# A change to a kernel

A Trainium2 kernel in raw Bass for eight cores. Each change is traced through the code before it is run; then its result is given, and at the end why.

## The inputs

The reference program's inputs, by name, type and shape, before any split over the cores:

~~~text
x: float32 [32, 128, 160]
ctx_2048: float32 [32, 128, 256]
L0_xattn_a1_wq: float32 [160, 1280]
L0_xattn_a1_wk: float32 [160, 1280]
L0_xattn_a1_wv: float32 [160, 1280]
L0_xattn_a1_wo: float32 [1280, 160]
L0_xattn_a1_bo: float32 [160]
L0_xattn_a2_wq: float32 [160, 1280]
L0_xattn_a2_wk: float32 [256, 1280]
L0_xattn_a2_wv: float32 [256, 1280]
L0_xattn_a2_wo: float32 [1280, 160]
L0_xattn_a2_bo: float32 [160]
L0_xattn_ff_w1: float32 [160, 1280]
L0_xattn_ff_b1: float32 [1280]
L0_xattn_ff_w2: float32 [640, 160]
L0_xattn_ff_b2: float32 [160]
L0_xattn_ln1_g: float32 [160]
L0_xattn_ln1_b: float32 [160]
L0_xattn_ln2_g: float32 [160]
L0_xattn_ln2_b: float32 [160]
L0_xattn_ln3_g: float32 [160]
L0_xattn_ln3_b: float32 [160]
L1_xattn_Wq: float32 [160, 160]
L1_xattn_Wk: float32 [160, 256]
L1_xattn_Wv: float32 [160, 256]
L1_xattn_Wk_ip: float32 [160, 256]
L1_xattn_Wv_ip: float32 [160, 256]
L1_xattn_Wo: float32 [160, 160]
L1_xattn_bo: float32 [160]
~~~

## The kernel

This version passes the check below. Parts that the changes do not touch are left out, as marked.

~~~python
from contextlib import ExitStack
import concourse.bass as bass
from concourse import mybir
F32 = mybir.dt.float32
F32R = mybir.dt.float32r
ACT = mybir.ActivationFunctionType
ALU = mybir.AluOpType
AX = mybir.AxisListType
CORES = 8
P = 128
B, N, C = 32 // CORES, 128, 160
T = B * N
CR = C - P
CTX = 256
KC = CTX // P
HEADS, DH = 20, 64
INNER = HEADS * DH
PAIRS = HEADS // 2
FF = 4 * C
FT = FF // P
EPS = 1e-5
SCALE = float(DH) ** -0.5
VCH = 512
VCHUNKS = -(-INNER // VCH)
H1, D1 = 20, 8
TEXT = 77
IP = N - TEXT
SCALE1 = float(D1) ** -0.5
QH = 32 // D1
Q1 = H1 // QH
W1 = B * Q1
SEGS = [(0, TEXT), (TEXT, N)]
GROUP_W = 2
OGROUPS = -(-Q1 // GROUP_W)
UNITS = 2 * PAIRS
DUOS = PAIRS // 2
K_AHEAD = 2
V_LATE = {(0, 1): (1, 0), (0, 2): (1, 1), (0, 3): (2, 0), (0, 4): (2, 1), (1, 2): (2, 0), (1, 3): (2, 1)}
KV_AHEAD = 2
WARM_UP = 12
ROUNDS = W1 // 2
LAG1_T, LAG1_V = 2, 3
SPLIT_ROUNDS = tuple(r for r in range(ROUNDS) if (2 * r + 1) % Q1 == 0)
QGROUP = VCH // P
GROUPS = W1 // QGROUP
QGROUPS = [(0, 4), (4, 8), (8, 10), (10, 12), (12, 16), (16, 20)]
QSLOTS = 16
K_STACKS = 2
HALF = INNER // 2
SLOTS = 8
def weight_chunks():
    order = [("k1", 0, 256), ("q1", 0, 256), ("v1", 0, 512), ("k1", 256, HALF), ("q1", 256, HALF), ("v1", 512, 1024),
             ("k1", HALF, INNER), ("q1", HALF, INNER), ("v1", 1024, INNER)]
    for name in ("k2", "v2", "q2", "w1"):
        order += [(name, 0, HALF), (name, HALF, INNER)]
    chunks = []
    for name, c0, c1 in order:
        for part in ((0, 1) if name in ("k2", "v2") else ("main", "rest")):
            chunks.append((name, part, c0, c1))
    return chunks
CHUNKS = weight_chunks()
EARLY = 12
LAYER_1 = 18
CONST_AT = 26
DVE_EARLY = 2
POOL_FIRST = 10
DVE_SPLITS = {0: (10, 11), 10: range(30, 34)}
ACT_SPLITS = {0: (12, 13), 2: (16, 17), 4: (20, 21), 6: (24, 25), 8: (28, 29)}
ACT_LATE = {0: (14, 15), 2: (18, 19), 4: (22, 23), 6: (26, 27)}
LOWS_BEHIND = {1: range(10, 14), 2: range(14, 16), 3: range(16, 18), 5: range(18, 22), 7: range(22, 26), 9: range(26, 30), 11: range(30, 34)}
HT = T // 2
KEYS_AT = {(0, FT - 2): (2,), (0, FT - 1): (3,), (1, 0): (4,)}
PARTS = [(0, 0, B), (1, 0, B), (2, 0, B // 2), (2, B // 2, B)]
def bank_tiles(first, own):
    return [("kv", b) for b in range(first, B, 2)] + [(own, h, t) for h in range(2) for t in range(FT)]
def places(tiles):
    return {t: i for i, t in enumerate(tiles)}
A_AT, B_AT = places(bank_tiles(0, "gate")), places(bank_tiles(1, "value"))
V_AT = places([(0, 0, b) for b in range(B)] + [(a, c, 2 * j + i) for (a, _), (c, j) in V_LATE.items() for i in range(2)])
AHEAD = [(c, b) for c in range(2) for b in range(B)]
def v_slot(a, c):
    return (a + c) % 2
def build(nc, x_d, ctx_d, weights_d, rests_d, wo1, wo2, w2, b1_cols, rows, l1_kv, l1_wq, l1_wo, ident_d, mask_d, spread_d, out_d):
    es = ExitStack()
    with es:
        def sb(name, shape, dt=F32):
            return es.enter_context(nc.sbuf_tensor(name, shape, dt))
        def sem(name):
            return es.enter_context(nc.semaphore(name))
# ... lines 90 to 114 left out
        n_hi = sb("n_hi", [P, T], F32R)
        n_lo = sb("n_lo", [P, T], F32R)
        n_rest = sb("n_rest", [P, T], F32R)
# ... lines 118 to 120 left out
        V = sb("V", [P, 2, B, VCH])
# ... lines 122 to 132 left out
        EXT = C + 2 * CR
# ... lines 134 to 142 left out
        UNIT = Q1 * P
# ... lines 144 to 171 left out
        pAB, pS01 = (es.enter_context(nc.psum_tensor(n, [P, 1024], F32)) for n in ("pAB", "pS01"))
        pA, pB, pS0, pS1 = (pair[:, i * 512:(i + 1) * 512] for pair in (pAB, pS01) for i in range(2))
        pT_, pO, pY0, pY1 = (es.enter_context(nc.psum_tensor(n, [P, 512], F32)) for n in ("pT_", "pO", "pY0", "pY1"))
# ... lines 175 to 181 left out
        norm_banks = [(pT_, pO)] * 3 + [(pY0, pY1)]
# ... lines 183 to 191 left out
        def yout(b):
            return pY[b // 2][:, (b % 2) * C:(b % 2) * C + C]
        qa_full, qa_done, ka_full, ka_done, projected = (
            sem(n) for n in ("qa_full", "qa_done", "ka_full", "ka_done", "projected"))
# ... lines 196 to 199 left out
        x_in = [sem(f"x_in{i}") for i in range(2)]
        stage_in = [sem(f"stage_in{i}") for i in range(SLOTS)]
        hi_done = [sem(f"hi_done{i}") for i in range(SLOTS)]
        lo_done = [sem(f"lo_done{i}") for i in range(SLOTS)]
        pool_const = sem("pool_const")
        stats_done, mv_ready, var_eps, rstd_ready, centred, scaled, ext_ready, nT_full, nhi_done, nlo_done, n_ready = (
            sem(n) for n in ("stats_done", "mv_ready", "var_eps", "rstd_ready", "centred", "scaled", "ext_ready", "nT_full",
                             "nhi_done", "nlo_done", "n_ready"))
# ... lines 208 to 223 left out
        def slot(i):
            name, part, c0, c1 = CHUNKS[i]
            k = i % SLOTS
            return staging[0:3 * CR if part == "rest" else P, k * HALF:k * HALF + c1 - c0]
        def hi_part(i):
            name, part, c0, c1 = CHUNKS[i]
            if part == "rest":
                return split[name][2][:, c0:c1]
            return split[name][0][:, c0:c1] if part == "main" else split[name][0][:, part, c0:c1]
        def lo_operands(i):
            name, part, c0, c1 = CHUNKS[i]
            if part == "rest":
                rest = split[name][2][2 * CR:3 * CR, c0:c1]
                return rest, slot(i)[2 * CR:3 * CR, :], rest.bitcast(F32)
            lo = split[name][1][:, c0:c1] if part == "main" else split[name][1][:, part, c0:c1]
            return lo, slot(i), hi_part(i).bitcast(F32)
        @block.sync
        def _(sp_eng):
            def load(i):
                name, part, c0, c1 = CHUNKS[i]
                if i >= SLOTS:
                    sp_eng.wait_ge(lo_done[i % SLOTS], i // SLOTS)
                if part == "rest":
                    source = rests_d[name][:, c0:c1]
                else:
                    k0 = 0 if part == "main" else part * P
                    source = weights_d[name][k0:k0 + P, c0:c1]
                sp_eng.dma_start(slot(i), source).then_inc(stage_in[i % SLOTS], 16)
            for i in range(2):
                sp_eng.dma_start(xc[:, 2 * i:2 * i + 2, :],
                                 x_d[2 * i:2 * i + 2].rearrange("b p c -> p b c")).then_inc(x_in[i], 16)
            sp_eng.wait_ge(x_in[0], 16)
            for i in range(EARLY):
                load(i)
            sp_eng.dma_start(ctx_raw, ctx_d.rearrange("b p d -> p b d")).then_inc(ctx_in, 16)
            for i in range(EARLY, LAYER_1):
                load(i)
            sp_eng.dma_start(wo[0][:, :, :], wo1.rearrange("(t p) n -> p t n", p=P)).then_inc(wA_in, 16)
            sp_eng.dma_start(row[:, :, :], rows[2:10].unsqueeze(0).broadcast_to([P, 8, C])).then_inc(rows_in, 16)
            for i in range(LAYER_1, len(CHUNKS)):
                load(i)
                if i == CONST_AT:
                    sp_eng.dma_start(mask[:, :], mask_d).then_inc(const_in, 16)
                    sp_eng.dma_start(spread[:, :, :], spread_d).then_inc(const_in, 16)
                    sp_eng.dma_start(b1c[:, :], b1_cols).then_inc(const_in, 16)
                    sp_eng.dma_start(kv_w1[:, :], l1_kv[1]).then_inc(kv1_in, 16)
                if CHUNKS[i][0] == "k2" and i + 1 < len(CHUNKS) and CHUNKS[i + 1][0] == "v2":
                    sp_eng.dma_start(wo[1][:, :, :], wo2.rearrange("(t p) n -> p t n", p=P)).then_inc(wB_in, 16)
            sp_eng.wait_ge(y_full, 1)
            sp_eng.dma_start(wo[0][:, 0:FT, :], w2.rearrange("(t p) n -> p t n", p=P)).then_inc(wA_in, 16)
            sp_eng.dma_start(kv_w0, l1_kv[0]).then_inc(wA_in, 16)
            for k in range(SLOTS):
                sp_eng.wait_ge(lo_done[k], len(range(k, len(CHUNKS), SLOTS)))
            sp_eng.dma_start(wo3, l1_wo.rearrange("k p n -> p k n")).then_inc(wo3_in, 16)
            sp_eng.wait_ge(y_full, 2)
            sp_eng.dma_start(wq_main, l1_wq[0:P]).then_inc(wB_in, 16)
            sp_eng.dma_start(rest1[:, :], l1_wq[P:C]).then_inc(wB_in, 16)
            for b in range(B):
                sp_eng.wait_ge(x3_done, b + 1)
                sp_eng.dma_start(out_d[b], xc[:, b, :]).then_inc(stored, 16)
            sp_eng.wait_ge(stored, 16 * B)
        @block.gpsimd
        def _(pool):
# ... lines 287 to 289 left out
            pool.memset(ones[:, :], 1.0).then_inc(pool_const, 1)
            pool.wait_ge(pool_const, 4)
            def low(i):
                pool.wait_ge(hi_done[i % SLOTS], i // SLOTS + 1)
                rest = CHUNKS[i][1] == "rest"
                if rest:
                    pool.wait_ge(lo_done[(i - 1) % SLOTS], (i - 1) // SLOTS + 1)
                lo, values, hi = lo_operands(i)
                pool.tensor_tensor(lo, values, hi, ALU.subtract).then_inc(lo_done[i % SLOTS], 1)
                if rest:
                    pool.wait_ge(lo_done[i % SLOTS], i // SLOTS + 1)
            def root(k):
                n, b0, b1 = PARTS[k]
                pool.wait_ge(mv_ready, B * n + b1)
                pool.tensor_tensor(rstd[:, 0, b0:b1], mv[:, b0:b1, 1], eps_t[:, b0:b1], ALU.add).then_inc(var_eps, 1)
                pool.wait_ge(var_eps, k + 1)
                pool.tensor_tensor(rstd[:, 1, b0:b1], rstd[:, 0, b0:b1], minus_half[:, b0:b1], ALU.pow).then_inc(rstd_ready, 1)
            def residual(f):
                if f == 0:
                    pool.wait_ge(rows_in, 16)
                    for arrived in x_in:
                        pool.wait_ge(arrived, 16)
                else:
                    pool.wait_ge(x_done, f + 1 if f == 3 else f)
                pool.tensor_tensor(xb[:, :, :], xc[:, :, :],
                                   row[:, 4 + f, :].unsqueeze(1).broadcast_to([P, B, C]), ALU.add).then_inc(xb_ready, 1)
            def normalise(u):
                for hh in range(2):
                    pool.wait_ge(r_done, 2 * u + hh + 1)
                    v = prob[:, u % 2, hh, :].rearrange("p (b n) -> p b n", b=B)
                    pool.tensor_tensor(v, v, rden[:, u % 2, hh, :].unsqueeze(2).broadcast_to([P, B, N]),
                                       ALU.mult).then_inc(norm_done, 1)
            def context_parts(kc):
                if kc == 0:
                    for k in range(SLOTS):
                        pool.wait_ge(lo_done[k], len(range(k, len(CHUNKS), SLOTS)))
                    pool.wait_ge(c_ready, 1)
                for c, (s0, s1), (z0, z1) in ((c_text, SEGS[0], SEGS[1]), (c_ip, SEGS[1], SEGS[0])):
                    pool.tensor_tensor(
                        c[:, kc, :, s0:s1],
                        c_hi[:, kc, :].bitcast(F32).rearrange("p (b n) -> p b n", b=B)[:, :, s0:s1],
                        c_lo[:, kc, :].bitcast(F32).rearrange("p (b n) -> p b n", b=B)[:, :, s0:s1], ALU.add)
                    pool.memset(c[:, kc, :, z0:z1], 0.0).then_inc(cm_ready, 1)
            root(0)
            pool.wait_ge(scaled, B)
            for i in range(DVE_EARLY, POOL_FIRST):
                low(i)
            for a in range(2):
                for p in range(PAIRS):
                    normalise(a * PAIRS + p)
                    for i in LOWS_BEHIND.get(a * PAIRS + p, ()):
                        low(i)
                    if (a, p) == (0, 6):
                        residual(0)
                    if a == 1 and 4 <= p < 4 + KC:
                        context_parts(p - 4)
                if a == 0:
                    residual(1)
                    root(1)
            def key_halves(b):
                if b % 2 == 0:
                    pool.wait_ge(a_done, A_AT["kv", b] + 1)
                else:
                    pool.wait_ge(b_done, B_AT["kv", b] + 1)
                if b >= K_STACKS:
                    pool.wait_ge(kT_full, (Q1 * (b - K_STACKS + 1) - 1) // QGROUP + 1)
                k = kv_raw[b][:, 0:C].rearrange("p (g d) -> p g d", g=Q1).unsqueeze(2).broadcast_to([P, Q1, 2, 32])
                stack = k_stack[b % K_STACKS]
                pool.tensor_tensor(stack[:, :, 0:4:2, :].bitcast(F32R), k,
                                   zero.unsqueeze(2).unsqueeze(3).broadcast_to([P, Q1, 2, 32]), ALU.add).then_inc(khi_done, 1)
                pool.wait_ge(khi_done, b + 1)
                pool.tensor_tensor(stack[:, :, 1:4:2, :], k, stack[:, :, 0:4:2, :], ALU.subtract).then_inc(k_split, 1)
# ... lines 362 to 375 left out
            def block_keys(w):
                pool.wait_ge(kT1_done, w // QGROUP + 1)
                pool.tensor_tensor(kbd[w].rearrange("p (h n) -> p h n", h=QH),
                                   kT1[:, w * N:(w + 1) * N].unsqueeze(1).broadcast_to([P, QH, N]),
                                   head_mask.unsqueeze(2).broadcast_to([P, QH, N]), ALU.mult).then_inc(kbd_done, 1)
            pool.wait_ge(o_full, UNITS)
            pool.memset(vz[:, :], 0.0).then_inc(vx_zero, 1)
            for b in range(K_STACKS):
                key_halves(b)
            for k in range(2, 4):
                root(k)
            for b in range(K_STACKS, B):
                key_halves(b)
            residual(2)
            pool.wait_ge(const_in, 16 * 3)
            for w in range(W1):
# ... lines 392 to 398 left out
            def attended(b):
                pool.wait_ge(r1_copied, b + 1)
                if b >= 2:
                    pool.wait_ge(y1_full, b - 1)
                pool.tensor_tensor(oT1[:, b % 2, :, :].rearrange("p k n -> p (k n)"), o_raw, r1_raw, ALU.mult).then_inc(o1_done, 1)
# ... lines 404 to 407 left out
                attended(b)
        @block.scalar
        def _(act):
            def high(i):
                act.wait_ge(stage_in[i % SLOTS], 16 * (i // SLOTS + 1))
                nc.scalar.activation(hi_part(i), slot(i), ACT.Copy).then_inc(hi_done[i % SLOTS], 1)
            def norm_halves(k):
                n, b0, b1 = PARTS[k]
                t = slice(b0 * N, b1 * N)
                act.wait_ge(nT_full, 2 * k + 1)
                nc.scalar.activation(n_hi[:, t], norm_banks[k][0][:, t], ACT.Copy).then_inc(nhi_done, 1)
                act.wait_ge(nT_full, 2 * k + 2)
                nc.scalar.activation(n_rest[0:3 * CR, t], norm_banks[k][1][0:3 * CR, t], ACT.Copy).then_inc(nhi_done, 1)
            def ahead_copy(i):
                c, b = AHEAD[i]
                act.wait_ge(ahead_full, i + 1)
                nc.scalar.activation(V[:, v_slot(1, c), b, :], duo[i % 2][0][:, :], ACT.Copy).then_inc(ahead_done, 1)
            def q_copy(a, p):
                u = a * PAIRS + p
                act.wait_ge(qa_full, u + 1)
                if u >= 2:
                    act.wait_ge(s_full, 2 * (u - 1))
                bank = {(1, 2): pX[0], (1, 3): pA}.get((a, p), duo[p % 2][0])
                nc.scalar.activation(qT[:, p % 2, :], bank[:, :], ACT.Copy, scale=SCALE).then_inc(qa_done, 1)
            def t_copy(a, p):
                u = a * PAIRS + p
                act.wait_ge(t_full, 2 * u + 2)
                nc.scalar.activation(pT_of[p % 2][1], pX[1][:, :], ACT.Copy).then_inc(turned[1], 1)
            def exps(a, p, heads=range(2)):
                u = a * PAIRS + p
                for hh in heads:
                    act.wait_ge(m_done, 2 * u + hh + 1)
                    if u >= 2:
                        act.wait_ge(t_full, 2 * (u - 2) + hh + 1)
                    for b in range(B):
                        last = nc.scalar.activation(prob[:, u % 2, hh, b * N:(b + 1) * N], duo[u % 2][hh][:, b * N:(b + 1) * N],
                                                    ACT.Exp, bias=nmx[:, u % 2, hh, b:b + 1],
                                                    accum_out=den[:, u % 2, hh, b:b + 1])
                    last.then_inc(e_done, 1)
            def kv_copy(b):
                if b % 2 == 0:
                    act.wait_ge(a_full, A_AT["kv", b] + 1)
                else:
                    act.wait_ge(b_full, B_AT["kv", b] + 1)
                bank = (pA, pB)[b % 2]
                nc.scalar.activation(kv_raw[b][:, 0:C], bank[:, 0:C], ACT.Copy, scale=SCALE1)
                nc.scalar.activation(kv_raw[b][:, C:2 * C], bank[:, C:2 * C],
                                     ACT.Copy).then_inc((a_done, b_done)[b % 2], 1)
            nc.scalar.dma_start(ln1[:, :], rows[0:2].rearrange("r c -> (r c)").unsqueeze(0)).then_inc(ln1_in, 16)
            nc.scalar.dma_start(ident[:, :], ident_d).then_inc(ident_in, 16)
            for i in range(2):
                high(i)
            act.wait_ge(pool_const, 4)
            norm_halves(0)
            for i in range(2, 8):
                high(i)
            for p in range(2):
                q_copy(0, p)
            for i in range(8, 10):
                high(i)
            def context_high():
                for kc in range(KC):
                    act.wait_ge(cT_full, kc + 1)
                    nc.scalar.activation(c_hi[:, kc, :], pY[kc][:, :], ACT.Copy).then_inc(chi_done, 1)
            for a in range(2):
                if a == 1:
# ... lines 474 to 518 left out
            def key_copy(j):
                act.wait_ge(kT_full, j + 1)
                nc.scalar.activation(kT1[:, j * T:(j + 1) * T], pS[j % 2][:, :], ACT.Copy).then_inc(kT1_done, 1)
            nc.scalar.activation(warm[:, 1:2], warm[:, 0:1], ACT.Gelu)
            def gate(h, t):
                k = h * FT + t
                act.wait_ge(a_full, A_AT["gate", h, t] + 1)
                if k == 0:
                    act.wait_ge(const_in, 16 * 3)
                if k >= 2:
                    act.wait_ge(b_done, B_AT["value", (k - 2) // FT, (k - 2) % FT] + 1)
                nc.scalar.activation(gl[:, k % 2, 0:HT], pA[:, 0:HT], ACT.Gelu, bias=b1c[:, FT + t:FT + t + 1]).then_inc(a_done, 1)
                for j in KEYS_AT.get((h, t), ()):
                    key_copy(j)
            def input_copies(i):
                act.wait_ge(xT_full, i + 1)
                t = slice(i * HT, (i + 1) * HT)
                nc.scalar.activation(xT[:, t], x_banks[i][:, 0:HT], ACT.Copy)
                nc.scalar.activation(xTr[:, t], x_banks[i][0:CR, HT:T], ACT.Copy).then_inc(xT_done, 1)
            def query_copy(j):
                act.wait_ge(qT_full, j + 1)
                w0, w1 = QGROUPS[j]
                if w0 >= QSLOTS:
                    act.wait_ge(s1_full, w1 - QSLOTS)
                to = qT1[:, w0 % QSLOTS * N:(w0 % QSLOTS + w1 - w0) * N]
                nc.scalar.activation(to, qT_at[j][:, 0:(w1 - w0) * N], ACT.Copy).then_inc(qT1_done, 1)
            def query_high(b):
                act.wait_ge(q_full, b + 1 if b < 2 else B)
                q = q_at[b].rearrange("p (g d) -> p g d", g=Q1).unsqueeze(2).broadcast_to([P, Q1, 2, 32])
                nc.scalar.activation(q_stack[b][:, :, 0:2, :].bitcast(F32R), q, ACT.Copy).then_inc(qhi_done, 1)
            for b in range(KV_AHEAD, B):
                kv_copy(b)
# ... lines 551 to 567 left out
            def turned_copies(r):
                for i in range(2):
                    w = 2 * r + i
                    act.wait_ge(t1_full, w + 1)
                    if r >= 2:
                        act.wait_ge(av1_full, w - 3)
                    nc.scalar.activation(pT_pairs[r % 2][i], pT1[i][:, :], ACT.Copy).then_inc(t1_done, 1)
            def window_exps(r):
                act.wait_ge(sub1_done, r + 1)
                both = prob1[:, 2 * (r % 2):2 * (r % 2) + 2, :, :]
                nc.scalar.activation(both, both, ACT.Exp).then_inc(e1_done, 1)
            def attended_copy(b):
                act.wait_ge(av1_full, Q1 * (b + 1))
                if b >= 1:
                    act.wait_ge(o1_done, b)
                if b < B - 1:
                    nc.scalar.activation(v_flat[:, o_at:r_at], pO[:, :], ACT.Copy).then_inc(o_copied, 1)
                else:
                    act.wait_ge(r1_done, B)
                    nc.scalar.activation(o_raw, o1, ACT.Copy).then_inc(o_copied, 1)
            def spread_copy(b):
                act.wait_ge(r1_full, b + 1)
                nc.scalar.activation(r1_raw, r1, ACT.Copy).then_inc(r1_copied, 1)
# ... lines 591 to 610 left out
        def _(pe):
            def mm(out, l, r, start, stop):
                return nc.tensor.matmul(out, l, r, start=start, stop=stop, skip_group_check=True)
            waited = set()
            def weights_ready(name, cols):
                for i, (n, _, c0, c1) in enumerate(CHUNKS):
                    if n == name and c0 < cols.stop and cols.start < c1 and i not in waited:
                        waited.add(i)
                        pe.wait_ge(lo_done[i % SLOTS], i // SLOTS + 1)
            def terms(name, cols, toks, by_token):
                if name in ("k2", "v2"):
                    hi, lo = split[name]
                    pairs = [(w[:, kc, cols], c[:, kc, toks]) for kc in range(KC)
                             for w, c in ((hi, c_hi), (hi, c_lo), (lo, c_hi))]
                else:
                    hi, lo, rest = split[name]
                    pairs = [(hi[:, cols], n_hi[:, toks]), (lo[:, cols], n_hi[:, toks]), (hi[:, cols], n_lo[:, toks]),
                             (rest[:, cols], n_rest[0:3 * CR, toks])]
                return [(t, w) if by_token else (w, t) for w, t in pairs]
            def product(out, passes, norm):
                for i, (l, r) in enumerate(passes):
                    if norm is not None:
                        if i == 0:
                            pe.wait_ge(nhi_done, 2 * norm + 1)
                        if i == 2:
                            pe.wait_ge(nlo_done, norm + 1)
                        if i == 3:
                            pe.wait_ge(n_ready, norm + 1)
                    last = mm(out, l, r, i == 0, i == len(passes) - 1)
                return last
            def into_a(i, name, cols, toks=slice(0, T), by_token=False, n=T, norm=None):
                weights_ready(name, cols)
                if i > 0:
                    pe.wait_ge(a_done, i)
                product(pA[:, 0:n], terms(name, cols, toks, by_token), norm).then_inc(a_full, 1)
            def into_b(i, name, cols, toks=slice(0, T), by_token=False, n=T, norm=None):
                weights_ready(name, cols)
                if i > 0:
                    pe.wait_ge(b_done, i)
                product(pB[:, 0:n], terms(name, cols, toks, by_token), norm).then_inc(b_full, 1)
            def values(bank, a, c, b):
                n = min(VCH, INNER - c * VCH)
                weights_ready(f"v{a + 1}", slice(c * VCH, c * VCH + n))
                return product(bank[:, 0:n], terms(f"v{a + 1}", slice(c * VCH, c * VCH + n), slice(b * N, (b + 1) * N), True), None)
            def late_values(a, c, b):
                i = V_AT[a, c, b]
                if (a, c) != (0, 0):
                    u = next(a * PAIRS + 2 * g for (l, g), (ch, j) in V_LATE.items() if (l, ch, j) == (a, c, b // 2))
                    pe.wait_ge(o_done, u - 1 + b % 2)
                elif b >= 2:
                    pe.wait_ge(v_done, b - 1)
                values(pX[b % 2], a, c, b).then_inc(v_full, 1)
            def values_ahead(i):
                if i < 2:
                    pe.wait_ge(e_done, 2 * (PAIRS - 2 + i) + 1)
                else:
                    pe.wait_ge(ahead_done, i - 1)
                values(duo[i % 2][0], 1, *AHEAD[i]).then_inc(ahead_full, 1)
            def norm_transposes(k):
                n, b0, b1 = PARTS[k]
                main, rest = norm_banks[k]
                for b in range(b0, b1):
                    pe.wait_ge(scaled, B * n + b + 1)
                    last = nc.tensor.transpose(main[:, b * N:(b + 1) * N], n_ext[:, b, 0:P], ident[:, :])
                last.then_inc(nT_full, 1)
                for b in range(b0, b1):
                    pe.wait_ge(ext_ready, B * n + b + 1)
                    last = nc.tensor.transpose(rest[0:3 * CR, b * N:(b + 1) * N], n_ext[:, b, P:P + 3 * CR], ident[:, :])
                last.then_inc(nT_full, 1)
# ... lines 680 to 695 left out
            def keys(a, p):
# ... lines 697 to 706 left out
                weights_ready(f"k{a + 1}", cols)
                product(bank[:, :], terms(f"k{a + 1}", cols, slice(0, T), False), None).then_inc(ka_full, 1)
            def p_transposes(a, p):
                u = a * PAIRS + p
# ... lines 711 to 757 left out
            def project(a, p):
                if p == 0:
                    if a == 0:
                        pe.wait_ge(c_ready, 1)
                        pe.wait_ge(wA_in, 16)
                    else:
                        pe.wait_ge(x_done, 1)
                        pe.wait_ge(wB_in, 16)
                pe.wait_ge(o_done, a * PAIRS + p + 1)
                for b in range(B):
                    last = mm(yout(b), oT_of[p][:, b * N:(b + 1) * N], wo[a][:, p, :], p == 0 and b % 2 == 0, p == PAIRS - 1)
                last.then_inc(y_full if p == PAIRS - 1 else projected, 1)
            def keys_values(b, kc):
# ... lines 771 to 782 left out
                if kc == KC - 1:
                    last.then_inc(full, 1)
            def key_transposes(j):
                if j < 2:
                    pe.wait_ge(e_done, 2 * UNITS)
                else:
                    pe.wait_ge(kT1_done, j - 1)
                pe.wait_ge(k_split, (QGROUP * j + QGROUP - 1) // Q1 + 1)
                for k in range(QGROUP):
                    b, g = divmod(QGROUP * j + k, Q1)
                    last = nc.tensor.transpose(pS[j % 2][:, k * N:(k + 1) * N],
                                               k_stack[b % K_STACKS][:, g, :, :].rearrange("p s d -> p (s d)"), ident[:, :])
                last.then_inc(kT_full, 1)
            def first_products():
                tiles = [(0, "k1", pB, 0), (2, "q1", pA, 0), (0, "k1", pS1, 1), (2, "q1", pS0, 1)]
                full = [ka_full, qa_full, ka_full, qa_full]
                for i in range(4):
                    for (chunk, name, bank, p), to in zip(tiles, full):
                        if i == 0:
                            pe.wait_ge(hi_done[chunk], 1)
                            pe.wait_ge(nhi_done, 1)
                        elif i == 1:
                            pe.wait_ge(lo_done[chunk], 1)
                        elif i == 2:
                            pe.wait_ge(nlo_done, 1)
                        else:
                            pe.wait_ge(lo_done[chunk + 1], 1)
                            pe.wait_ge(n_ready, 1)
                        l, r = terms(name, slice(p * P, (p + 1) * P), slice(0, T), False)[i]
                        last = mm(bank[:, :], l, r, i == 0, i == 3)
                        if i == 3:
                            last.then_inc(to, 1)
                waited.update(range(4))
            pe.wait_ge(pool_const, 4)
            pe.wait_ge(ln1_in, 16)
            mm(pS1[:, 0:2 * C], ones[:, :], ln1[:, :], True, True).then_inc(ln1_full, 1)
            pe.wait_ge(ident_in, 16)
            for _ in range(WARM_UP):
# ... lines 821 to 823 left out
            def context_transposes():
                pe.wait_ge(ctx_in, 16)
                for kc in range(KC):
                    for b in range(B):
                        last = nc.tensor.transpose(pY[kc][:, b * N:(b + 1) * N], ctx_raw[:, b, kc * P:(kc + 1) * P],
                                                   ident[:, :])
                    last.then_inc(cT_full, 1)
# ... lines 831 to 909 left out
            def input_transposes(i):
                pe.wait_ge(x_done, 3 + i)
                for k in range(2):
                    nc.tensor.transpose(x_banks[i][:, k * N:(k + 1) * N], xc[:, 2 * i + k, 0:P], ident[:, :])
                for k in range(2):
                    last = nc.tensor.transpose(x_banks[i][0:CR, (2 + k) * N:(3 + k) * N], xc[:, 2 * i + k, P:C], ident[:, :])
                last.then_inc(xT_full, 1)
            def queries(b):
                if b % 2 == 0:
                    pe.wait_ge(xT_done, b // 2 + 1)
                if b == 0:
                    pe.wait_ge(kT1_done, GROUPS)
                    pe.wait_ge(wB_in, 16 * 3)
                t = slice(b * N, (b + 1) * N)
                mm(q_at[b], xT[:, t], wq_main, b < 3, False)
                mm(q_at[b], xTr[:, t], rest1[:, :], False, b != 2).then_inc(q_full, 1)
            def query_transposes(j):
                w0, w1 = QGROUPS[j]
                pe.wait_ge(q_split, (w1 - 1) // Q1 + 1 if j < 3 else B)
                if j in (1, 4, 5):
                    pe.wait_ge(qT1_done, j)
                for w in range(w0, w1):
                    b, g = divmod(w, Q1)
                    last = nc.tensor.transpose(qT_at[j][:, (w - w0) * N:(w - w0 + 1) * N],
                                               q_stack[b][:, g, :, :].rearrange("p s d -> p (s d)"), ident[:, :])
                last.then_inc(qT_full, 1)
# ... lines 936 to 948 left out
            def window_transposes(r):
                pe.wait_ge(e1_done, r + 1)
                for i in range(2):
                    w = 2 * r + i
                    if w == 0:
                        pe.wait_ge(qT1_done, 3)
                    if r >= 1:
                        pe.wait_ge(t1_done, w - 1)
                    for h in range(QH):
                        last = nc.tensor.transpose(pT1[i][:, h * N:(h + 1) * N], prob1[:, w % 4, h, :], ident[:, :])
                    last.then_inc(t1_full, 1)
# ... lines 960 to 987 left out
            def y1_product(b):
                if b == 0:
                    pe.wait_ge(wo3_in, 16)
                if b < B - 1:
                    pe.wait_ge(o1_done, b + 1)
                for k in range(OGROUPS):
                    if b == B - 1:
                        pe.wait_ge(last_done, k + 1)
                    last = mm(y1, oT1[:, b % 2, k, :], wo3[:, k, :], k == 0, k == OGROUPS - 1)
                last.then_inc(y1_full, 1)
# ... lines 998 to 1049 left out
        def _(dve):
            def low(i):
                dve.wait_ge(hi_done[i % SLOTS], i // SLOTS + 1)
                lo, raw, hi = lo_operands(i)
                nc.vector.tensor_tensor(lo, raw, hi, ALU.subtract).then_inc(lo_done[i % SLOTS], 1)
            def high(i):
                dve.wait_ge(stage_in[i % SLOTS], 16 * (i // SLOTS + 1))
                if CHUNKS[i][0] == "w1" and CHUNKS[i - 1][0] != "w1":
                    dve.wait_ge(qa_full, PAIRS)
                nc.vector.tensor_copy(hi_part(i), slot(i)).then_inc(hi_done[i % SLOTS], 1)
            def norm_stats(k):
                n, b0, b1 = PARTS[k]
                for b in range(b0, b1):
                    if n == 0 and b % 2 == 0:
                        dve.wait_ge(x_in[b // 2], 16)
                    nc.vector.bn_stats(stat[:, b, :], xc[:, b, :]).then_inc(stats_done, 1)
                for b in range(b0, b1):
                    dve.wait_ge(stats_done, B * n + b + 1)
                    nc.vector.bn_aggr(mv[:, b, :], stat[:, b, :]).then_inc(mv_ready, 1)
            def norm_row(i):
                return pS1[:, i * C:(i + 1) * C] if i < 2 else row[:, i - 2, :]
            def norm_centre(k):
                n, b0, b1 = PARTS[k]
                for b in range(b0, b1):
                    dve.wait_ge(mv_ready, B * n + b + 1)
                    nc.vector.scalar_tensor_tensor(out=n_ext[:, b, 0:C], in0=xc[:, b, :], scalar=mv[:, b, 0:1],
                                                   in1=norm_row(2 * n), op0=ALU.subtract, op1=ALU.mult).then_inc(centred, 1)
            def norm_scale(k):
                n, b0, b1 = PARTS[k]
                dve.wait_ge(rstd_ready, k + 1)
                for b in range(b0, b1):
                    dve.wait_ge(centred, B * n + b + 1)
                    nc.vector.scalar_tensor_tensor(out=n_ext[:, b, 0:C], in0=n_ext[:, b, 0:C], scalar=rstd[:, 1, b:b + 1],
                                                   in1=norm_row(2 * n + 1), op0=ALU.mult, op1=ALU.add).then_inc(scaled, 1)
                    if b % 2 == 1:
                        dve.wait_ge(scaled, B * n + b + 1)
                        nc.vector.tensor_copy(n_ext[:, b - 1:b + 1, C:C + 2 * CR].rearrange("p b (s c) -> p b s c", s=2),
                                              n_ext[:, b - 1:b + 1, P:C].unsqueeze(2).broadcast_to([P, 2, 2, CR])).then_inc(
                                                  ext_ready, 2)
            def norm_lows(k):
                n, b0, b1 = PARTS[k]
                t = slice(b0 * N, b1 * N)
                main, rest = norm_banks[k]
                dve.wait_ge(nhi_done, 2 * k + 1)
                nc.vector.tensor_tensor(n_lo[:, t], main[:, t], n_hi[:, t].bitcast(F32), ALU.subtract).then_inc(nlo_done, 1)
                dve.wait_ge(nhi_done, 2 * k + 2)
                nc.vector.tensor_tensor(n_rest[CR:2 * CR, t], rest[CR:2 * CR, t],
                                        n_rest[CR:2 * CR, t].bitcast(F32), ALU.subtract).then_inc(n_ready, 1)
            def v_copy(a, c, b):
                n = min(VCH, INNER - c * VCH)
                dve.wait_ge(v_full, V_AT[a, c, b] + 1)
                nc.vector.tensor_copy(V[:, v_slot(a, c), b, 0:n], pX[b % 2][:, 0:n]).then_inc(v_done, 1)
            def k_copy(a, p):
                u = a * PAIRS + p
                dve.wait_ge(ka_full, u + 1)
                if u >= 2:
                    dve.wait_ge(s_full, 2 * (u - 1))
                bank = {(1, 2): pX[1], (1, 3): pB}.get((a, p), duo[p % 2][1])
                nc.vector.tensor_copy(kT[:, p % 2, :], bank[:, :]).then_inc(ka_done, 1)
            def maximum(a, p, hh):
                u = a * PAIRS + p
                dve.wait_ge(s_full, 2 * u + hh + 1)
                nc.vector.tensor_reduce(nmx[:, u % 2, hh, :], duo[u % 2][hh][:, :].rearrange("p (b n) -> p b n", b=B), AX.X,
                                        ALU.max, negate=True).then_inc(m_done, 1)
            def inverse(a, p, hh):
                u = a * PAIRS + p
                dve.wait_ge(e_done, 2 * u + hh + 1)
                if u >= 2:
                    dve.wait_ge(norm_done, 2 * (u - 2) + hh + 1)
                nc.vector.reciprocal(rden[:, u % 2, hh, :], den[:, u % 2, hh, :]).then_inc(r_done, 1)
            def t_copy(a, p):
                u = a * PAIRS + p
                dve.wait_ge(t_full, 2 * u + 1)
                nc.vector.tensor_copy(pT_of[p % 2][0], pX[0][:, :]).then_inc(turned[0], 1)
            def o_copy(a, p):
                dve.wait_ge(o_full, a * PAIRS + p + 1)
                if p % 2 == 1 and p < PAIRS - 1:
                    dve.wait_ge(projected, a * (PAIRS - 1) + p)
                nc.vector.tensor_copy(oT_of[p], pX[p % 2][:, :]).then_inc(o_done, 1)
            def add_residual(f, halves=range(2)):
                dve.wait_ge(xb_ready, f + 1)
                for j in halves:
                    dve.wait_ge(y_full, f + 1 if f < 2 else 3 + j)
                    last = nc.vector.tensor_tensor(xc[:, 2 * j:2 * j + 2, :],
                                                   pY[j][:, 0:2 * C].rearrange("p (b c) -> p b c", b=2),
                                                   xb[:, 2 * j:2 * j + 2, :], ALU.add)
                last.then_inc(x_done, 1)
                if f < 2:
                    dve.wait_ge(x_done, f + 1)
            norm_stats(0)
            dve.wait_ge(ln1_full, 1)
            norm_centre(0)
            norm_scale(0)
            for i in range(DVE_EARLY):
                low(i)
            norm_lows(0)
            for p in range(2):
                k_copy(0, p)
            def context_low():
                for kc in range(KC):
                    dve.wait_ge(chi_done, kc + 1)
                    last = nc.vector.tensor_tensor(c_lo[:, kc, :], pY[kc][:, :], c_hi[:, kc, :].bitcast(F32), ALU.subtract)
                last.then_inc(c_ready, 1)
            for a in range(2):
                if a == 1:
                    add_residual(0)
                    norm_stats(1)
                    dve.wait_ge(rows_in, 16)
                    norm_centre(1)
                    norm_scale(1)
                    norm_lows(1)
                for p in range(0, PAIRS, 2):
                    if (a, p) != (1, 2):
                        for hh in range(2):
                            maximum(a, p, hh)
                    if (a, p) == (1, 0):
# ... lines 1166 to 1217 left out
                for i in range(2):
                    o_copy(a, PAIRS - 2 + i)
                if a == 0:
                    for i in DVE_SPLITS[PAIRS]:
                        high(i)
            add_residual(1)
            norm_stats(2)
            norm_centre(2)
            norm_stats(3)
            norm_scale(2)
            norm_centre(3)
            norm_lows(2)
            norm_scale(3)
            def hidden(h, t):
                k = h * FT + t
                dve.wait_ge(b_full, B_AT["value", h, t] + 1)
                dve.wait_ge(a_done, A_AT["gate", h, t] + 1)
                nc.vector.scalar_tensor_tensor(out=hT[:, t, h * HT:(h + 1) * HT], in0=pB[:, 0:HT], scalar=b1c[:, t:t + 1],
                                               in1=gl[:, k % 2, 0:HT], op0=ALU.add, op1=ALU.mult).then_inc(b_done, 1)
            def query_lows(b):
                dve.wait_ge(qhi_done, 2 * (b // 2) + 2 if b >= 2 else b + 1)
                q = q_at[b].rearrange("p (g d) -> p g d", g=Q1).unsqueeze(2).broadcast_to([P, Q1, 2, 32])
                stack = q_stack[b]
                nc.vector.tensor_tensor(stack[:, :, 2:4, :], q, stack[:, :, 0:2, :], ALU.subtract).then_inc(q_split, 1)
            def window_maxima(r):
                sc = pairs[r % 2][:, :].rearrange("p (h n) -> p h n", n=N)
                top = tops[r % 2]
                dve.wait_ge(s1_full, 2 * r + 2)
                for sg, (s0, s1) in enumerate(SEGS):
                    nc.vector.tensor_reduce(top[:, sg, :], sc[:, :, s0:s1], AX.X, ALU.max, negate=True).then_inc(mx1_done, 1)
            def shift(r):
                sc = pairs[r % 2][:, :].rearrange("p (h n) -> p h n", n=N)
                to = prob1[:, 2 * (r % 2):2 * (r % 2) + 2, :, :].rearrange("p w h n -> p (w h) n")
                top = tops[r % 2]
                if r >= 2:
                    dve.wait_ge(t1_full, 2 * r - 2)
                for sg, (s0, s1) in enumerate(SEGS):
                    dve.wait_ge(mx1_done, 2 * r + sg + 1)
                    last = nc.vector.tensor_tensor(to[:, :, s0:s1], sc[:, :, s0:s1],
                                                   top[:, sg, :].unsqueeze(2).broadcast_to([P, 2 * QH, s1 - s0]), ALU.add)
                last.then_inc(sub1_done, 1)
            def sums_inverted(b):
                if b < B - 1:
                    dve.wait_ge(o_copied, b + 1)
                else:
                    dve.wait_ge(av1_full, W1)
                if b >= 1:
                    dve.wait_ge(r1_full, b)
                nc.vector.reciprocal(rden1, sums_raw if b < B - 1 else sums1).then_inc(r1_done, 1)
            def attended_last():
                dve.wait_ge(o_copied, B)
                for k in range(OGROUPS):
                    dve.wait_ge(r1_full, B + k)
                    nc.vector.tensor_tensor(oT1[:, (B - 1) % 2, k, :], o_raw[:, k * N:(k + 1) * N], r1_last[k],
                                            ALU.mult).then_inc(last_done, 1)
            def result(b):
                dve.wait_ge(xb_ready, 4)
                dve.wait_ge(y1_full, b + 1)
                nc.vector.tensor_tensor(xc[:, b, :], y1, xb[:, b, :], ALU.add).then_inc(x3_done, 1)
# ... lines 1277 to 1305 left out
def kernel(**inputs):
# ... lines 1307 to 1309 left out
    def f(name):
        return np.asarray(inputs[name])
# ... lines 1312 to 1314 left out
    for name, full in split.items():
# ... lines 1316 to 1319 left out
    rows = ["L0_xattn_ln1_g", "L0_xattn_ln1_b", "L0_xattn_ln2_g", "L0_xattn_ln2_b", "L0_xattn_ln3_g", "L0_xattn_ln3_b",
            "L0_xattn_a1_bo", "L0_xattn_a2_bo", "L0_xattn_ff_b2", "L1_xattn_bo"]
# ... lines 1322 to 1345 left out
    for name, v in a.items():
        arrays[f"in_{name}"] = v = np.ascontiguousarray(v)
        shape = (B, *v.shape[1:]) if name in ("x", "ctx") else v.shape
        aps[name] = nc.dram_tensor(f"in_{name}", shape, mybir.dt.from_np(v.dtype), kind="ExternalInput").ap()
    out = nc.dram_tensor("out", (B, N, C), F32, kind="ExternalOutput").ap()
# ... lines 1351 to 1357 left out
~~~

## The check

Each version is built for the chip and then run in the instruction-level simulator with its race detector on. The run must end, and the outputs must be finite and agree with the reference within bounds. A version can fail by a data race, a semaphore race, a deadlock, NaN or inf, wrong values, a read of memory that it has not written, or a refusal by the build. The simulator fills memory that was never written with NaN and refuses most reads of bytes that still belong to an earlier tile. The race detector takes semaphore waits and drains, with what follows from them, as order. Queue order serves between TensorE's matmuls and transposes, except in the row-tile case below; on another engine it does not order a compute instruction's write after an earlier compute instruction's read, whatever the distance. It also counts as data races, when nothing orders them, two engines on one PSUM bank and 32-partition quadrant, reads included; two matmuls from different row tiles of one tiling mode into one bank and quadrant; and two Pool instructions in which different Q7 cores both read or both write the same 16 partitions, the cores being counted from each operand's start partition. A wait on an engine's compute instruction covers its earlier compute instructions. Most reads of SBUF or PSUM bytes last written under another tensor's name are refused, padding included.

## Change 1, to the kernel above

~~~diff
--- before.py
+++ after.py
@@ -53,8 +53,8 @@
              ("k1", HALF, INNER), ("q1", HALF, INNER), ("v1", 1024, INNER)]
     for name in ("k2", "v2", "q2", "w1"):
         order += [(name, 0, HALF), (name, HALF, INNER)]
-    chunks = []
-    for name, c0, c1 in order:
+    chunks = [(*first[:1], part, *first[1:]) for part in ("main", "rest") for first in order[:2]]
+    for name, c0, c1 in order[2:]:
         for part in ((0, 1) if name in ("k2", "v2") else ("main", "rest")):
             chunks.append((name, part, c0, c1))
     return chunks
@@ -62,7 +62,7 @@
 EARLY = 12
 LAYER_1 = 18
 CONST_AT = 26
-DVE_EARLY = 2
+DVE_EARLY = (0, 2)
 POOL_FIRST = 10
 DVE_SPLITS = {0: (10, 11), 10: range(30, 34)}
 ACT_SPLITS = {0: (12, 13), 2: (16, 17), 4: (20, 21), 6: (24, 25), 8: (28, 29)}
@@ -71,6 +71,7 @@
 HT = T // 2
 KEYS_AT = {(0, FT - 2): (2,), (0, FT - 1): (3,), (1, 0): (4,)}
 PARTS = [(0, 0, B), (1, 0, B), (2, 0, B // 2), (2, B // 2, B)]
+ROOTS = [(0, 0, B // 2), (0, B // 2, B)] + PARTS[1:]
 def bank_tiles(first, own):
     return [("kv", b) for b in range(first, B, 2)] + [(own, h, t) for h in range(2) for t in range(FT)]
 def places(tiles):
@@ -252,7 +253,8 @@
             for i in range(2):
                 sp_eng.dma_start(xc[:, 2 * i:2 * i + 2, :],
                                  x_d[2 * i:2 * i + 2].rearrange("b p c -> p b c")).then_inc(x_in[i], 16)
-            sp_eng.wait_ge(x_in[0], 16)
+            for arrived in x_in:
+                sp_eng.wait_ge(arrived, 16)
             for i in range(EARLY):
                 load(i)
             sp_eng.dma_start(ctx_raw, ctx_d.rearrange("b p d -> p b d")).then_inc(ctx_in, 16)
@@ -293,13 +295,14 @@
                 pool.wait_ge(hi_done[i % SLOTS], i // SLOTS + 1)
                 rest = CHUNKS[i][1] == "rest"
                 if rest:
-                    pool.wait_ge(lo_done[(i - 1) % SLOTS], (i - 1) // SLOTS + 1)
+                    last = max(set(range(i)) - set(DVE_EARLY))
+                    pool.wait_ge(lo_done[last % SLOTS], last // SLOTS + 1)
                 lo, values, hi = lo_operands(i)
                 pool.tensor_tensor(lo, values, hi, ALU.subtract).then_inc(lo_done[i % SLOTS], 1)
                 if rest:
                     pool.wait_ge(lo_done[i % SLOTS], i // SLOTS + 1)
             def root(k):
-                n, b0, b1 = PARTS[k]
+                n, b0, b1 = ROOTS[k]
                 pool.wait_ge(mv_ready, B * n + b1)
                 pool.tensor_tensor(rstd[:, 0, b0:b1], mv[:, b0:b1, 1], eps_t[:, b0:b1], ALU.add).then_inc(var_eps, 1)
                 pool.wait_ge(var_eps, k + 1)
@@ -331,9 +334,11 @@
                         c_lo[:, kc, :].bitcast(F32).rearrange("p (b n) -> p b n", b=B)[:, :, s0:s1], ALU.add)
                     pool.memset(c[:, kc, :, z0:z1], 0.0).then_inc(cm_ready, 1)
             root(0)
+            root(1)
             pool.wait_ge(scaled, B)
-            for i in range(DVE_EARLY, POOL_FIRST):
-                low(i)
+            for i in range(POOL_FIRST):
+                if i not in DVE_EARLY:
+                    low(i)
             for a in range(2):
                 for p in range(PAIRS):
                     normalise(a * PAIRS + p)
@@ -345,7 +350,7 @@
                         context_parts(p - 4)
                 if a == 0:
                     residual(1)
-                    root(1)
+                    root(2)
             def key_halves(b):
                 if b % 2 == 0:
                     pool.wait_ge(a_done, A_AT["kv", b] + 1)
@@ -382,7 +387,7 @@
             pool.memset(vz[:, :], 0.0).then_inc(vx_zero, 1)
             for b in range(K_STACKS):
                 key_halves(b)
-            for k in range(2, 4):
+            for k in range(3, 5):
                 root(k)
             for b in range(K_STACKS, B):
                 key_halves(b)
@@ -411,13 +416,15 @@
             def high(i):
                 act.wait_ge(stage_in[i % SLOTS], 16 * (i // SLOTS + 1))
                 nc.scalar.activation(hi_part(i), slot(i), ACT.Copy).then_inc(hi_done[i % SLOTS], 1)
-            def norm_halves(k):
+            def norm_half(k, part):
                 n, b0, b1 = PARTS[k]
                 t = slice(b0 * N, b1 * N)
-                act.wait_ge(nT_full, 2 * k + 1)
-                nc.scalar.activation(n_hi[:, t], norm_banks[k][0][:, t], ACT.Copy).then_inc(nhi_done, 1)
-                act.wait_ge(nT_full, 2 * k + 2)
-                nc.scalar.activation(n_rest[0:3 * CR, t], norm_banks[k][1][0:3 * CR, t], ACT.Copy).then_inc(nhi_done, 1)
+                rows = slice(0, (P, 3 * CR)[part])
+                act.wait_ge(nT_full, 2 * k + part + 1)
+                nc.scalar.activation((n_hi, n_rest)[part][rows, t], norm_banks[k][part][rows, t], ACT.Copy).then_inc(nhi_done, 1)
+            def norm_halves(k):
+                for part in range(2):
+                    norm_half(k, part)
             def ahead_copy(i):
                 c, b = AHEAD[i]
                 act.wait_ge(ahead_full, i + 1)
@@ -455,10 +462,11 @@
                                      ACT.Copy).then_inc((a_done, b_done)[b % 2], 1)
             nc.scalar.dma_start(ln1[:, :], rows[0:2].rearrange("r c -> (r c)").unsqueeze(0)).then_inc(ln1_in, 16)
             nc.scalar.dma_start(ident[:, :], ident_d).then_inc(ident_in, 16)
-            for i in range(2):
-                high(i)
+            high(0)
             act.wait_ge(pool_const, 4)
-            norm_halves(0)
+            norm_half(0, 0)
+            high(1)
+            norm_half(0, 1)
             for i in range(2, 8):
                 high(i)
             for p in range(2):
@@ -794,10 +802,9 @@
                                                k_stack[b % K_STACKS][:, g, :, :].rearrange("p s d -> p (s d)"), ident[:, :])
                 last.then_inc(kT_full, 1)
             def first_products():
-                tiles = [(0, "k1", pB, 0), (2, "q1", pA, 0), (0, "k1", pS1, 1), (2, "q1", pS0, 1)]
-                full = [ka_full, qa_full, ka_full, qa_full]
+                tiles = [(0, "k1", pB, 0, ka_full), (0, "k1", pS1, 1, ka_full), (1, "q1", pA, 0, qa_full), (1, "q1", pS0, 1, qa_full)]
                 for i in range(4):
-                    for (chunk, name, bank, p), to in zip(tiles, full):
+                    for chunk, name, bank, p, to in tiles if i < 3 else tiles[::2] + tiles[1::2]:
                         if i == 0:
                             pe.wait_ge(hi_done[chunk], 1)
                             pe.wait_ge(nhi_done, 1)
@@ -806,7 +813,7 @@
                         elif i == 2:
                             pe.wait_ge(nlo_done, 1)
                         else:
-                            pe.wait_ge(lo_done[chunk + 1], 1)
+                            pe.wait_ge(lo_done[chunk + 2], 1)
                             pe.wait_ge(n_ready, 1)
                         l, r = terms(name, slice(p * P, (p + 1) * P), slice(0, T), False)[i]
                         last = mm(bank[:, :], l, r, i == 0, i == 3)
@@ -1057,8 +1064,7 @@
                 if CHUNKS[i][0] == "w1" and CHUNKS[i - 1][0] != "w1":
                     dve.wait_ge(qa_full, PAIRS)
                 nc.vector.tensor_copy(hi_part(i), slot(i)).then_inc(hi_done[i % SLOTS], 1)
-            def norm_stats(k):
-                n, b0, b1 = PARTS[k]
+            def norm_stats(n, b0, b1):
                 for b in range(b0, b1):
                     if n == 0 and b % 2 == 0:
                         dve.wait_ge(x_in[b // 2], 16)
@@ -1068,15 +1074,13 @@
                     nc.vector.bn_aggr(mv[:, b, :], stat[:, b, :]).then_inc(mv_ready, 1)
             def norm_row(i):
                 return pS1[:, i * C:(i + 1) * C] if i < 2 else row[:, i - 2, :]
-            def norm_centre(k):
-                n, b0, b1 = PARTS[k]
+            def norm_centre(n, b0, b1):
                 for b in range(b0, b1):
                     dve.wait_ge(mv_ready, B * n + b + 1)
                     nc.vector.scalar_tensor_tensor(out=n_ext[:, b, 0:C], in0=xc[:, b, :], scalar=mv[:, b, 0:1],
                                                    in1=norm_row(2 * n), op0=ALU.subtract, op1=ALU.mult).then_inc(centred, 1)
-            def norm_scale(k):
-                n, b0, b1 = PARTS[k]
-                dve.wait_ge(rstd_ready, k + 1)
+            def norm_scale(n, b0, b1):
+                dve.wait_ge(rstd_ready, ROOTS.index((n, b0, b1)) + 1)
                 for b in range(b0, b1):
                     dve.wait_ge(centred, B * n + b + 1)
                     nc.vector.scalar_tensor_tensor(out=n_ext[:, b, 0:C], in0=n_ext[:, b, 0:C], scalar=rstd[:, 1, b:b + 1],
@@ -1136,13 +1140,16 @@
                 last.then_inc(x_done, 1)
                 if f < 2:
                     dve.wait_ge(x_done, f + 1)
-            norm_stats(0)
+            norm_stats(*ROOTS[0])
             dve.wait_ge(ln1_full, 1)
-            norm_centre(0)
-            norm_scale(0)
-            for i in range(DVE_EARLY):
-                low(i)
+            norm_centre(*ROOTS[0])
+            norm_stats(*ROOTS[1])
+            norm_centre(*ROOTS[1])
+            for half in ROOTS[:2]:
+                norm_scale(*half)
+            low(DVE_EARLY[0])
             norm_lows(0)
+            low(DVE_EARLY[1])
             for p in range(2):
                 k_copy(0, p)
             def context_low():
@@ -1153,10 +1160,10 @@
             for a in range(2):
                 if a == 1:
                     add_residual(0)
-                    norm_stats(1)
+                    norm_stats(*PARTS[1])
                     dve.wait_ge(rows_in, 16)
-                    norm_centre(1)
-                    norm_scale(1)
+                    norm_centre(*PARTS[1])
+                    norm_scale(*PARTS[1])
                     norm_lows(1)
                 for p in range(0, PAIRS, 2):
                     if (a, p) != (1, 2):
@@ -1221,13 +1228,13 @@
                     for i in DVE_SPLITS[PAIRS]:
                         high(i)
             add_residual(1)
-            norm_stats(2)
-            norm_centre(2)
-            norm_stats(3)
-            norm_scale(2)
-            norm_centre(3)
+            norm_stats(*PARTS[2])
+            norm_centre(*PARTS[2])
+            norm_stats(*PARTS[3])
+            norm_scale(*PARTS[2])
+            norm_centre(*PARTS[3])
             norm_lows(2)
-            norm_scale(3)
+            norm_scale(*PARTS[3])
             def hidden(h, t):
                 k = h * FT + t
                 dve.wait_ge(b_full, B_AT["value", h, t] + 1)
~~~

### Trace

1. The hunks in order.
- `weight_chunks`: the first four chunks become k1 main, q1 main, k1 rest, q1 rest; slots 0-3 hold other contents.
- `DVE_EARLY = (0, 2)`: names the two chunks whose lows run on the Vector engine.
- `ROOTS`: five parts, norm 0 split into batches 0-1 and 2-3.
- SP: waits for both `x_in` before loading weights.
- Pool `low`: a rest chunk waits on the newest earlier chunk not in `DVE_EARLY`; `root` indexes `ROOTS`; one more root, and later ones renumbered; early lows are all of 0-9 except 0 and 2.
- Scalar: `norm_half(k, part)`; `high(1)` moves between the two halves of norm 0 (banks pT_, pO).
- PE `first_products`: tile order and chunk numbers, banks pB, pS1, pA, pS0.
- Vector: norm helpers take a part tuple; norm 0 runs in halves; low(0), `norm_lows(0)`, low(2).

2. Chunk list. `(*first[:1], part, *first[1:])` with first = ("k1", 0, 256) gives ("k1", "main", 0, 256). So 0 = k1 main, 1 = q1 main, 2 = k1 rest, 3 = q1 rest. `order[2:]` then gives 4 = v1 main, 5 = v1 rest, and so on: 18 chunks up to 17, k2 at 18-21, v2 at 22-25, q2 at 26-29, w1 at 30-33. Total 34 as before, so `CONST_AT`, the k2/v2 boundary at 21 and the w1 test at 30 keep their meaning. Slots stay within 256 columns for 0-3, and a rest slot has rows 0:96.

3. Does each slot get reused safely? Load 8 waits `lo_done[0]` >= 1 (Vector low(0)), load 9 `lo_done[1]` >= 1 (Pool low(1)), load 10 `lo_done[2]` >= 1 (Vector low(2)), load 11 `lo_done[3]` >= 1 (Pool low(3)). Each low first waits its `hi_done`, so the Scalar read of the slot is covered too. `lo_done[2]` then gets its second increment from Pool low(10), which needs `hi_done[2]` >= 2, from Vector high(10), which needs `stage_in[2]` >= 32, from load 10, which itself waited for the first increment. The two increments are therefore ordered, although from two engines; slot 0 has the same chain through low(8). No wait at 1 can be met first by the second one.

4. Pool rest chunks use partitions 64-95 of both operands, so their Q7 cores differ from those of a 128-partition instruction. The Trainium skill, on the GPSIMD engine, says consecutive Pool instructions are no barrier between Q7 cores, and that the producer's completion semaphore must be waited on. Trip i = 3: {0, 1, 2} minus {0, 2} leaves 1, so the wait is `lo_done[1]` >= 1, which is the Pool instruction directly before. After it comes `lo_done[3]` >= 1, before low(4). Trip i = 5: last = 4. Trip i = 9: last = 8, `lo_done[0]` >= 2, and the second increment is Pool's. Trip i = 11: last = 10, `lo_done[2]` >= 2. Trip i = 33: last = 32. In `LOWS_BEHIND` ranges begin at even numbers, so each rest chunk directly follows its predecessor. Had the old `i - 1` stayed, i = 3 would have waited on the Vector engine's chunk; the new set expression closes it.

5. Root numbering. root(0) waits `mv_ready` >= 2, root(1) >= 4, root(2) >= 8, root(3) >= 10, root(4) >= 12. `var_eps` k + 1 counts one per root. `norm_scale` waits `ROOTS.index(...) + 1`: (0,0,2) gives 1, (0,2,4) gives 2, PARTS[1] = (1,0,4) gives 3, PARTS[2] gives 4, PARTS[3] gives 5. The calls `root(2)` and `range(3, 5)` match.

6. Can root(0) collide with the Vector engine working on batches 2-3? It reads `mv[:, 0:2, 1]` and writes `rstd` columns 0:2, while the Vector engine writes `mv[:, 2:4]`. root(1) writes columns 2:4 of `rstd` while norm_scale reads columns 0 and 1. All disjoint. When root(2) rewrites all columns, `mv_ready` >= 8 follows Vector instructions that waited `rstd_ready` >= 2, so both older reads of `rstd[:, 0]` by Pool and those of `rstd[:, 1]` by Vector are behind it.

7. Vector counters by hand for norm 0. Stats for b = 0, 1 bring `stats_done` to 2, aggregates bring `mv_ready` to 2, `ln1_full` is waited, centring brings `centred` to 2. Then 3 and 4 for the second half. norm_scale b = 0, 1: `scaled` 2, wait, copy, `ext_ready` 2; b = 2, 3: `scaled` 4, `ext_ready` 4. `x_in[1]` is waited at b = 2. The numbers equal the absolute `B * n + b + 1`. Rewriting `stat` and `mv` for norm 1 comes after waits on `mv_ready` 4 and `centred` 4, and after the roots.

8. Scalar order and the banks pT_, pO. `nT_full` 1 means the main transposes are finished, then `n_hi` is copied from pT_; high(1); `nT_full` 2, then rows 0:96 of pO into `n_rest`. `nhi_done` counts 1, 2. Vector `norm_lows(0)` reads pT_ after 1 and pO after 2, each after Scalar has left that bank. The local `rows` in `norm_half` shadows the parameter only there; the `ln1` DMA stands outside it. For k = 2 and 3 the column slices 0:256 and 256:512 are unchanged.

9. pS1 holds the broadcast norm row until norm_scale of batch 3 has read it. In the new tile order the second matmul writes pS1. The first tile has waited `nhi_done` >= 1, which follows `nT_full` 1, which follows `scaled` >= 4, the last Vector read of pS1. Closed by `pe.wait_ge(nhi_done, 1)`.

10. Products. i = 0 waits `hi_done[0]`, `hi_done[1]`; i = 1 `lo_done[0]`, `lo_done[1]`; i = 2 `nlo_done`; i = 3 `lo_done[2]`, `lo_done[3]` and `n_ready`. Those are k1 and q1 rest, whose lows waited for their highs. Each bank sees its own passes 0 to 3, with start only at the first; no two groups share a bank. The last pass order is pB, pA, pS1, pS0, so `ka_full` 1 is pB and 2 is pS1, `qa_full` 1 is pA and 2 is pS0: the pairs' order is as before. `waited.update(range(4))` still names exactly the four chunks waited for.

11. Could the engines wait in a circle? Vector low(0) needs Scalar high(0), which needs only a load. `norm_lows(0)` needs high(1) and PE transposes, already enabled by `scaled` and `ext_ready`. Vector low(2) needs Scalar high(2), which follows norm_half(0, 1). Pool low(1) and low(3) need Scalar highs 1 and 3. PE's last pass needs these, then Scalar's `q_copy` frees high(8), and load 8 had `lo_done[0]`. Loads 10 and 11 wait on lows that need no later load. The chain is acyclic.

12. Operand legality: Vector low(2) takes both inputs and its output from start partition 64, all in one quadrant, so the Trainium skill's hang clause for Vector inputs in different quadrants does not apply. Bodies of `keys`, `query` and others are partly left out; the printed changes leave their counters as they were.

13. Weighing: nothing unordered, miscounted or circular appears. The riskiest new access is Pool low(3) next to low(1), closed by `last = max(set(range(i)) - set(DVE_EARLY))`; next is the pS1 matmul, closed by the `nhi_done` wait. The forecast is that this version passes.

Verdict before the run: it passes the check (chance of passing: 91 in 100).

### Result

The version passed the check. It also gave the right result on a Trainium2 chip.

## Why change 1 passed

A near version failed with a data race:

~~~text
RaceCondition: Serialization hazard (Pool instruction with Q7 core 4 reading SBUF partitions 64-79 then Pool instruction with Q7 core 0 reading SBUF partitions 64-79): the earlier instruction is Pool instruction #14 and engine Pool is only synchronized with Pool instructions through #13 when the current instruction issues; two Q7 cores both reading, or both writing, the same 16 SBUF partitions at the same time can corrupt data and hang the Pool engine (seen on trn2 hardware). Make the Pool engine wait for the earlier instruction's completion before it issues the current one.
Earlier instruction:
[cut]
~~~

From that version to this one:

~~~diff
--- before.py
+++ after.py
@@ -296,5 +296,6 @@
                 rest = CHUNKS[i][1] == "rest"
                 if rest:
-                    pool.wait_ge(lo_done[(i - 1) % SLOTS], (i - 1) // SLOTS + 1)
+                    last = max(set(range(i)) - set(DVE_EARLY))
+                    pool.wait_ge(lo_done[last % SLOTS], last // SLOTS + 1)
                 lo, values, hi = lo_operands(i)
                 pool.tensor_tensor(lo, values, hi, ALU.subtract).then_inc(lo_done[i % SLOTS], 1)
~~~

The near version broke on Pool. Chunk 3 (q1 rest) reads from start partition 64, so its Q7 core 0 reads partitions 64-79, which core 4 reads in the 128-partition `low(1)`. The message gives the rule: two cores reading the same 16 partitions need a wait on the earlier instruction's completion.

In the base kernel each rest chunk that Pool split followed its main chunk, which Pool itself had split, so `(i - 1)` named a Pool instruction. Here chunk 2 belongs to the Vector engine through `DVE_EARLY = (0, 2)`. With the old line, chunk 3 waits on `lo_done[2]`, a Vector increment that says nothing of `low(1)`. That fits the near version's report: core 4, then core 0, on partitions 64-79, with Pool synchronized only through #13 and the earlier instruction #14. The message as printed does not name the lines, but the old and new lines name different waits only for i = 3, so the pair is `low(1)` followed by `low(3)`.

`last = max(set(range(i)) - set(DVE_EARLY))` gives 1 for i = 3, so the wait becomes `lo_done[1]` at 1, Pool's own preceding split. For i = 5 it gives 4 and for i = 9 it gives 8, as before. The trailing `if rest:` wait orders chunk 3 before `low(4)`.

The trace in hindsight. The forecast was right. Step 4 decided it: it ran i = 3 to `lo_done[1]` and said that under the old `i - 1` this chunk "would have waited on the Vector engine's chunk", which fits the near version's failure. Step 1 is false in one detail: it says that slots 0-3 hold other contents, but chunk 0 is still k1 main and chunk 3 still q1 rest, so only slots 1 and 2 change. The verdict did not turn on it. The pass bears out the `pS1` order of step 9, the slot reuse of step 3 and the acyclic chain of step 11. Step 12 leaves the counters in bodies such as `keys` and `query` to left-out lines, but the verdict did not hang on them.

To carry over. When work in a Pool sequence with different start partitions is reordered or partly moved to another engine, recompute which instruction each Pool wait names. Wherever different Q7 cores both read, or both write, the same 16 partitions, it (or an explicit drain between them) must cover Pool's own earlier instruction of that pair.
